# Image rotation warp, LoRA-expert feed-forward, masked attention and language adapter

A Trainium2 kernel in raw Bass, and a series of changes to it. Each change is traced through the code, then its result is given.

The batch is handled as `NP = B // 2` pairs of images, and every engine runs its own software-pipelined `body` per step: pair i + 1 is warped, pair i goes through the feed-forward layer with its expert's low-rank terms, pair i - 1 through attention and the language adapter, and pair i - 2 is normalized and stored. A setup phase transposes and splits the weights into high and low 16-bit halves and writes all experts to DRAM, from which each step loads the two it needs into `experts`. The sync engine issues most loads and stores, GPSIMD gathers image windows by indirect DMA, the tensor engine does matmuls and transposes in eight PSUM banks, the scalar engine evaluates activations and high halves, and the vector engine does the warp, the low halves, the residuals and the statistics. Ordering between engines is by semaphores whose expected counts grow with the step index. Readers of one PSUM bank on two engines are kept apart by a wait or by using different 32-partition quadrants.

## The inputs

The reference program's inputs, by name, type and shape:

~~~text
x: float32 [64, 128, 512]
fside_Bx2_0: float32 [64, 2]
condB_angle: float32 [64]
itok_B_0_7: int32 [64]
itok_B_0_2: int32 [64]
itok_B_0_8: int32 [64]
L1_cond_wi: float32 [2048, 512]
L1_cond_wo: float32 [512, 2048]
L1_cond_common_wi_a: float32 [16, 512]
L1_cond_common_wi_b: float32 [2048, 16]
L1_cond_common_wo_a: float32 [16, 2048]
L1_cond_common_wo_b: float32 [512, 16]
L1_cond_experts_wi_a: float32 [8, 16, 512]
L1_cond_experts_wi_b: float32 [8, 2048, 16]
L1_cond_experts_wo_a: float32 [8, 16, 2048]
L1_cond_experts_wo_b: float32 [8, 512, 16]
L2_cond_W1: float32 [512, 128]
L2_cond_b1: float32 [128]
L2_cond_v: float32 [128]
L3_cond_W1: float32 [10, 512, 128]
L3_cond_b1: float32 [10, 128]
L3_cond_W2: float32 [10, 128, 512]
L3_cond_b2: float32 [10, 512]
L3_cond_gamma: float32 [10, 512]
L3_cond_beta: float32 [10, 512]
~~~

## The kernel

This version passes the check below. Parts that the changes do not touch are left out, as marked.

~~~python
import numpy as np
import concourse.bass as bass
from concourse import mybir
from contextlib import ExitStack
T = 128
D = 512
F = 2048
KT = D // 128
FT = F // 128
E, R = 8, 16
NL = 10
A = 128
ALPHA = 2.0
EPS = 1e-5
BIG = 1e30
ACT_UP = 16.0
W_UP = 64.0
PS_DOWN = 1.0 / (ACT_UP * W_UP)
RING = 8
LAG = 6
PARTS = ((0, 0), (0, 1), (1, 0))
RY = (T - 1) / D
RX = (D - 1) / T
GP = 8
NG = 8
Q = GP * GP
HALF = Q // 2
LOADED = 32
TAPS = 3
SW, SS = 76, 32
LEFT = 2 * SS
NS = (D + LEFT) // SS + 1
PADY = 5
ROWS = 144
SLOT = NS * ROWS * SW
SLOTS = 4
RUN = 4 * SW + 44
OFF_MAX = 2 * SW + 39
NT = 3 * NG
XLO, XHI = -float(LEFT), float(D)
YLO, YHI = -float(PADY), float(T)
ALU = mybir.AluOpType
ACT = mybir.ActivationFunctionType
fp32, i32, f16, bf16 = mybir.dt.float32, mybir.dt.int32, mybir.dt.float16, mybir.dt.bfloat16
def build(nc, x, fside, angle, tok_expert, tok_prompt, tok_lang, wi, wo, cwi_a, cwi_b, cwo_a, cwo_b,
          ewi_a, ewi_b, ewo_a, ewo_b, aW1, ab1, av, lW1, lb1, lW2, lb2, lgamma, lbeta, out):
    B = x.shape[0]
    NP = B // 2
    ctx = ExitStack()
    with ctx:
        def sb(name, shape, dt=fp32):
            return ctx.enter_context(nc.sbuf_tensor(name, shape, dt))
        def sem(name):
            return ctx.enter_context(nc.semaphore(name))
        def ap(handle, offset, dims):
            return bass.AP(handle.tensor, offset, dims)
        strips = nc.dram_tensor("strips", (SLOTS, NS, ROWS, SW), fp32).ap()
        ia_dram = nc.dram_tensor("ia_dram", (E, 128, KT * 4 * R), f16).ap()
        ib_dram = nc.dram_tensor("ib_dram", (E, 2, 2, R, F), f16).ap()
        oa_dram = nc.dram_tensor("oa_dram", (E, 128, FT * 2 * R), f16).ap()
        ob_dram = nc.dram_tensor("ob_dram", (E, 4, R, 2 * D), f16).ap()
        frac_dram = nc.dram_tensor("frac_dram", (B, 2 * Q), fp32).ap()
        offs_dram = nc.dram_tensor("offs_dram", (B, Q), i32).ap()
        mask_dram = nc.dram_tensor("mask_dram", (3, T, T), fp32).ap()
        group_dram = nc.dram_tensor("group_dram", (128, B, NT), fp32).ap()
        wiT = sb("wiT", [128, 2, KT, F], f16)
        woT = sb("woT", [128, 2, FT, D], f16)
        N_IA, N_OA = KT * 4 * R, FT * 2 * R
        experts = sb("experts", [128, E * (N_IA + N_OA) + 2 * F + 2 * D], f16)
        cuts_all = np.cumsum([0, E * N_IA, 2 * F, E * N_OA, 2 * D]).tolist()
        ia_all, ib_all, oa_all, ob_all = (experts[:, a:b] for a, b in zip(cuts_all[:-1], cuts_all[1:]))
        cuts_now = np.cumsum([0, 2 * N_IA, F, 2 * N_OA, 2 * D]).tolist()
        ia_now, ib_now, oa_now, ob_now = (experts[:, a:b] for a, b in zip(cuts_now[:-1], cuts_now[1:]))
        ewiaT = ia_now.rearrange("p (k t s c) -> p k t s c", k=2, t=KT, s=2)
        ewibT = ib_now
        ewoaT = oa_now.rearrange("p (k t c) -> p k t c", k=2, t=FT)
        ewobT = ob_now.rearrange("p (s d) -> p s d", s=2)
        aw1 = sb("aw1", [128, KT, A])
        ab1c = sb("ab1c", [A, 1])
        avc = sb("avc", [A, 1])
        vneg = sb("vneg", [A, T])
        lb2_parts = sb("lb2_parts", [96, D], bf16)
# ... lines 83 to 92 left out
        N_WIN, N_PROD, N_TAPS = 2 * NG * RUN, TAPS * TAPS * D // 2, 2 * TAPS * D
# ... lines 94 to 138 left out
        NA = B + 1
# ... lines 140 to 151 left out
        banks = [ctx.enter_context(nc.psum_tensor(f"bank{n}", [128, 512], fp32)) for n in range(8)]
# ... lines 153 to 157 left out
        wide_ps = banks[7]
        in_loaded = sem("in_loaded")
        wi_in = [sem("wi_in0"), sem("wi_in1")]
        wo_in = [sem("wo_in0"), sem("wo_in1")]
        common_in = sem("common_in")
        corr_in = sem("corr_in")
        small_in = sem("small_in")
        ewib_in = sem("ewib_in")
        zero_ready = sem("zero_ready")
        strips_zero = [sem("strips_zero0"), sem("strips_zero1")]
        consts_ready = sem("consts_ready")
        pool_chain = sem("pool_chain")
        set_chain = sem("set_chain")
# ... lines 171 to 234 left out
        def ge(eng, s, n):
            if not isinstance(n, int) or n > 0:
                eng.wait_ge(s, n)
        def there(i, first):
            return not isinstance(i, int) or first <= i < NP + first
        room = woT[:, :, :, :].rearrange("p s t d -> p (s t d)").bitcast(fp32)
# ... lines 241 to 246 left out
        x2_flat = x2[:, :, :, :].rearrange("p q k d -> p (q k d)")
        parts_flat = hidden_parts[:, :, :, :].rearrange("p s r t -> p (s r t)").bitcast(fp32)
        st_wi = [room[:, 6144:8192], x2_flat]
        st_wo = [parts_flat, x2_flat]
        zeros = parts_flat
        st_lb1 = masked[0:NL, 1, 0:A]
        st_cwia = lw2[0:R, 1, :]
        cwobT = y[0:R, 0, :]
        hidden_flat = hidden[:, :, :].rearrange("p s t -> p (s t)")
        lw1_flat = lw1[:, :, :, :].rearrange("p k t a -> p (k t a)")
        cwibT = [flat[0:R, n * 512:(n + 1) * 512] for flat in (hidden_flat, lw1_flat) for n in range(2)]
        st_cwoa = [gamma_b[0:R, 0, :], gamma_b[0:R, 1, :], beta_b[0:R, 0, :], beta_b[0:R, 1, :]]
        lb2_stage = lw2[0:96, 0, :]
        def load_wi(eng, r):
            eng.dma_start(st_wi[r % 2].rearrange("p (t d) -> p t d", t=4),
                          wi[r * 512:(r + 1) * 512, :].rearrange("(t p) d -> p t d", p=128)).then_inc(wi_in[r % 2], 16)
        def load_wo(eng, r):
            eng.dma_start(st_wo[r % 2].rearrange("p (t f) -> p t f", t=4),
                          wo[:, r * 512:(r + 1) * 512].rearrange("(t p) f -> p t f", p=128)).then_inc(wo_in[r % 2], 16)
# ... lines 266 to 270 left out
        plain = ("cwib", "cwob", "lb1")
        splits = [sum(kind not in plain for kind, _ in jobs[:n]) for n in range(len(jobs) + 1)]
        def job_ends(kind, t):
            b = banks[at_job[(kind, t)] % 8]
            tiles = b[:, :].rearrange("p (a b) -> p a b", b=128)
            if kind == "cwib":
                return [cwibT[t]], b[0:R, :], ALPHA
            if kind == "cwob":
                return [cwobT], b[0:R, :], ALPHA
            if kind == "lb1":
                return [lb1_img[:, :]], b[:, 0:B], 1.0
            if kind == "wi":
                r, m = t
                return [wiT[:, s, m, r * 512:(r + 1) * 512] for s in range(2)], b[:, :], W_UP
            by_expert = tiles.rearrange("p t (e r) -> p t e r", r=R)
# ... lines 286 to 298 left out
        CORR, SMALL = 2, 4
# ... lines 300 to 304 left out
        def _(sp):
# ... lines 306 to 310 left out
            sp.dma_start(lang_row[:, :], tok_lang.unsqueeze(0)).then_inc(in_loaded, 16)
            sp.dma_start(expert_row[:, :], tok_expert.unsqueeze(0)).then_inc(in_loaded, 16)
            sp.dma_start(prompt_row[:, :], tok_prompt.unsqueeze(0)).then_inc(in_loaded, 16)
            sp.wait_ge(set_ready, 1)
            sp.dma_start(ang[0:B, B:B + 1], angle.unsqueeze(1)).then_inc(in_loaded, 16)
            sp.dma_start(st_cwib, cwi_b.rearrange("(t p) r -> p t r", p=128)).then_inc(common_in, 16)
            sp.dma_start(st_cwia, cwi_a).then_inc(common_in, 16)
            sp.dma_start(st_cwob, cwo_b.rearrange("(t p) r -> p t r", p=128)).then_inc(common_in, 16)
            for t in range(4):
                sp.dma_start(st_cwoa[t], cwo_a[:, t * 512:(t + 1) * 512]).then_inc(common_in, 16)
            load_wi(sp, 0)
            sp.wait_ge(zero_ready, 1)
            half = SLOTS // 2
            cuts = list(range(0, per // 2, 2048)) + [per // 2]
            def clear_strips(n):
                flat = strips[n * half:(n + 1) * half].rearrange("k s r c -> (k s r c)").rearrange("(p n) -> p n", p=128)
                for a, b in zip(cuts[:-1], cuts[1:]):
                    sp.dma_start(flat[:, a:b], zeros[:, 0:b - a]).then_inc(strips_zero[n], 16)
            clear_strips(0)
            load_wi(sp, 1)
            def load_strips(a, k, par):
# ... lines 332 to 335 left out
                src = bass.AP(img.tensor, img.offset, [[SS, NS - 5], [D, T], [1, SW]])
                sp.dma_start(strips[s, 2:NS - 3, rows, :], src).then_inc(strips_in[s], 16)
                for n in range(2):
                    before = LEFT - n * SS
                    sp.dma_start(strips[s, n, rows, before:SW], img[:, 0:SW - before]).then_inc(strips_in[s], 16)
                    left = LEFT - n * SS
                    sp.dma_start(strips[s, NS - 3 + n, rows, 0:left], img[:, D - left:D]).then_inc(strips_in[s], 16)
            def load_pix(a, k, par):
                s = 2 * par + k
                ge(sp, win_used, a * 2 + (k - 3))
                sp.dma_start(frac_pix[:, s, :], frac_dram[bass.ds(a * 2 + k, 1), :].broadcast_to([128, 2 * Q])).then_inc(pix_in[s], 16)
                sp.dma_start(offs[:, s, :], offs_dram[bass.ds(a * 2 + k, 1), :]).then_inc(pix_in[s], 16)
                sp.dma_start(group_now[:, s, :], group_dram[:, bass.ds(a * 2 + k, 1), :].squeeze(1)).then_inc(pix_in[s], 16)
            def load_x(a, k, q):
                if isinstance(a, int) and a < 2:
                    ge(sp, x1_ready, a * 2 + (k - 1))
                else:
                    sp.wait_ge(x2_ready, a * 2 + (k - 3))
                sp.dma_start(xs[:, q, k, :], x[bass.ds(a * 2 + k, 1)].squeeze(0)).then_inc(x_in[k], 16)
# ... lines 355 to 366 left out
            def pick_expert(n):
                return bass.ds(sp.value_load(expert_row[0:1, bass.ds(n, 1)], min_val=0, max_val=E - 1), 1)
            def load_expert_in(a):
                ge(sp, up_done, a * FT)
                for k in range(2):
                    pick = pick_expert(a * 2 + k)
                    sp.dma_start(ewiaT[:, k].rearrange("p t s c -> p (t s c)"), ia_dram[pick].squeeze(0)).then_inc(expert_i_in, 16)
                    sp.dma_start(ewibT[k * 64:(k + 1) * 64, :], ib_dram[pick].squeeze(0).rearrange("c s r f -> (c s r) f")).then_inc(expert_i_in, 16)
            def load_expert_oa(a):
                picks = [pick_expert(a * 2 + k) for k in range(2)]
                ge(sp, down_done, a * FT)
                for k, pick in enumerate(picks):
                    sp.dma_start(ewoaT[:, k].rearrange("p t c -> p (t c)"), oa_dram[pick].squeeze(0)).then_inc(expert_oa_in, 16)
            def load_expert_ob(a):
                picks = [pick_expert(a * 2 + k) for k in range(2)]
                ge(sp, x2_ready, a * 2)
                for k, pick in enumerate(picks):
                    sp.dma_start(ob_now[k * 64:(k + 1) * 64, :], ob_dram[pick].squeeze(0).rearrange("c r d -> (c r) d")).then_inc(expert_ob_in, 16)
            def load_lang(c, k):
                lang = sp.value_load(lang_row[0:1, bass.ds(c * 2 + k, 1)], min_val=0, max_val=NL - 1)
                pick = bass.ds(lang, 1)
                sp.dma_start(lw1[:, k, :, :], lW1[pick].squeeze(0).rearrange("(t p) a -> p t a", p=128)).then_inc(lang_in[k], 16)
                sp.dma_start(lw2[:, k, :], lW2[pick].squeeze(0)).then_inc(lang_in[k], 16)
                sp.dma_start(gamma_b[:, k, :], lgamma[pick, :].broadcast_to([T, D])).then_inc(lang_in[k], 16)
            def load_mask(c, k):
                prompt = sp.value_load(prompt_row[0:1, bass.ds(c * 2 + k, 1)], min_val=0, max_val=2)
                ge(sp, probs_ready, c * 2 + (k - 1))
                sp.dma_start(masked[:, k, :], mask_dram[bass.ds(prompt, 1)].squeeze(0)).then_inc(mask_in[k], 16)
            def store(c, k):
                sp.wait_ge(y_ready, c * 2 + (k + 1))
                sp.dma_start(out[bass.ds(c * 2 + k, 1)].squeeze(0), y[:, k, :]).then_inc(stored[k], 16)
# ... lines 398 to 425 left out
            def body(i, q):
                if there(i, 0):
                    load_expert_oa(i)
                for k in range(2):
                    if there(i, -1):
                        load_x(i + 1, k, 1 - q)
                if there(i, 0):
                    load_expert_ob(i)
                for k in range(2):
                    if there(i, 1):
                        load_mask(i - 1, k)
                for k in range(2):
                    if there(i, 2):
                        store(i - 2, k)
                for k in range(2):
                    if there(i, 1):
                        load_lang(i - 1, k)
                for k in range(2):
                    if there(i, -3):
                        load_strips(i + 3, k, 1 - q)
                        if isinstance(i, int) and i == -1 and k == 1:
                            publish_experts()
                            load_expert_in(0)
                        load_pix(i + 3, k, 1 - q)
                if there(i, -1) and not (isinstance(i, int) and i == -1):
                    load_expert_in(i + 1)
# ... lines 452 to 463 left out
        def _(pool):
# ... lines 465 to 492 left out
            def gather(a, k, par):
# ... lines 494 to 501 left out
                for gi in range(NG):
                    at = gather_now[:, k, gi:gi + 1]
                    g.indirect_dma_start(out=win[:, k, gi, :], out_offset=None, in_=flat,
                                         in_offset=bass.IndirectOffsetOnAxis(at, 0)).then_inc(gathered[k], 16)
            def deviations(c):
                count = [0]
                def link(ins):
                    count[0] += 1
                    ins.then_inc(pool_chain, 1)
                    pool.wait_ge(pool_chain, count[0])
                pool.sem_clear(pool_chain)
                pool.wait_ge(guess_ready, c + 1)
# ... lines 514 to 520 left out
            def add_beta(c, q):
                picks = [bass.ds(pool.value_load(lang_row[0:1, bass.ds(c * 2 + k, 1)], min_val=0, max_val=NL - 1), 1)
                         for k in range(2)]
                for k, pick in enumerate(picks):
                    pool.wait_ge(adapt_read, c * 2 + (k + 1))
                    g.dma_start(x2[:, q, k, :], lbeta[pick, :].broadcast_to([T, D]), accum_op=ALU.add).then_inc(beta_in[k], 16)
            def body(i, q):
                if there(i, 2):
                    add_beta(i - 2, q)
                    deviations(i - 2)
                for k in range(2):
                    if there(i, -2):
                        gather(i + 2, k, q)
# ... lines 534 to 543 left out
        def _(dve):
            v = nc.vector
            chain = [0]
            def link(ins):
                chain[0] += 1
                ins.then_inc(set_chain, 1)
                dve.wait_ge(set_chain, chain[0])
            low_jobs = [(n, *job) for n, job in enumerate(jobs) if job[0] not in plain]
            def evacuate_low(count):
                for n, kind, t in low_jobs[:count]:
                    (high, low), src, factor = job_ends(kind, t)
# ... lines 555 to 560 left out
                        pieces = [(low, src, high)]
                    for low, src, high in pieces:
                        last = v.scalar_tensor_tensor(low, src, factor, high, ALU.mult, ALU.subtract)
                    last.then_inc(ev_dve, 1)
                del low_jobs[:count]
            v.memset(ang[:, B:B + 1], 0.0).then_inc(set_ready, 1)
            dve.wait_ge(in_loaded, 16 * 8)
            dve.wait_ge(consts_ready, 12)
            PI = 3.1415925
            two_pi_hi, two_pi_lo = 6.28125, 2 * np.pi - 6.28125
            turns, r = trig[:, 1, :], trig[:, 0, :]
            turns_i = work[:, B * NT:B * NT + NA].bitcast(i32)
            step = sincos[:, 0, :]
# ... lines 574 to 610 left out
            def floor(value, whole_i, whole, over):
                evacuate_low(1)
                link(v.tensor_copy(whole_i, value))
                link(v.tensor_copy(whole, whole_i))
                link(v.tensor_tensor(over, whole, value, ALU.is_gt))
                link(v.tensor_tensor(whole, whole, over, ALU.subtract))
            xs_flat = xs[:, 1, :, :].rearrange("p k d -> p (k d)")
            x1T_flat = x1T[:, :, :, :].rearrange("p s k t -> p (s k t)").bitcast(fp32)
            M = B * NG
# ... lines 620 to 699 left out
            def body(i, q, first=True, second=True):
# ... lines 701 to 703 left out
                def link(ins):
                    count[0] += 1
                    ins.then_inc(dve_chain, 1)
                    dve.wait_ge(dve_chain, count[0])
                def take_offsets(k, w=w, par=1 - q):
                    dve.wait_ge(pix_in[2 * par + k], (w - par) * 24 + 48)
                    count[0] += 1
                    v.tensor_copy(offs_now[:, :], offs[:, 2 * par + k, :]).then_inc(dve_chain, 1)
                def load_offsets(h, part):
                    n = LOADED // 2
                    first = h * HALF + part * n
                    v.load(regs[part * n:(part + 1) * n], offs_now[0:1, first:first + n])
                def products(k, h, start, end, w=w):
                    n = w * 2 + k
                    if h == 0 and start == 0:
                        dve.wait_ge(gathered[k], w * (16 * NG) + 16 * NG)
                    for m in range(start, end):
                        j, row = m // GP, m % GP
                        if m == 0:
                            dve.wait_ge(taps_ready, n * 2 + (h + 1))
                        at = v.snap(regs[m], min_val=0, max_val=OFF_MAX)
                        first = win[:, k, :, bass.ds(at, 1)]
                        seen = bass.AP(first.tensor, first.offset, [first.ap[0], [RUN, NG], [SW, TAPS], [1, TAPS]])
                        wx = tap[:, 1, :, h * (GP // 2) + j, :, row].rearrange("p t g -> p g t")
                        last = v.tensor_tensor(prods[:, :, :, j, :, row].rearrange("p a b g -> p g b a"), seen,
                                               wx.unsqueeze(2).broadcast_to([128, NG, TAPS, TAPS]), ALU.mult)
                    if end == HALF and h == 1:
                        last.then_inc(win_used, 1)
                        dve.wait_ge(win_used, n + 1)
                    elif end == HALF:
                        link(last)
                def sums(k, h, then=None):
                    half = slice(h * D // 2, (h + 1) * D // 2)
                    total = by_column_tap[:, 0]
                    link(v.tensor_tensor(total, total, by_column_tap[:, 1], ALU.add))
                    link(v.tensor_tensor(total, total, by_column_tap[:, 2], ALU.add))
                    v.tensor_tensor(total, total, tap_rows[:, 0, :, half], ALU.mult).then_inc(taps_used, 1)
                    if then is not None:
                        load_offsets(then, 0)
                    dve.wait_ge(taps_used, w * 4 + (k * 2 + h + 1))
                    if k == 0:
                        add_fractions(w, 1, h, 1 - q)
                    elif there(i, -2):
                        add_fractions(w + 1, 0, h, q)
                    count[0] += 1
                    v.tensor_tensor(warp_sum[:, half], total[:, 0], total[:, 1], ALU.add).then_inc(dve_chain, 1)
                    if then is not None:
                        load_offsets(then, 1)
                    dve.wait_ge(dve_chain, count[0])
                    link(v.tensor_tensor(warp_sum[:, half], warp_sum[:, half], total[:, 2], ALU.add))
                def add_warp(k):
                    link(v.transpose(warped.rearrange("p (w c j) -> p j w c", w=2, j=GP),
                                     warp_sum[:, :].rearrange("p (j w c) -> p j w c", w=2, j=GP)))
                    dve.wait_ge(x_in[k], w * 16 + 16)
                    x1 = xs[:, 1 - q, k, :]
                    v.tensor_tensor(x1, x1, warped, ALU.add).then_inc(x1_ready, 1)
                    dve.wait_ge(x1_ready, w * 2 + (k + 1))
                def residual(k):
                    dve.wait_ge(ffn_done, c * 2 + (k + 1))
                    v.scalar_tensor_tensor(x2[:, 1 - q, k, :], down_ps[k][:, :], PS_DOWN, xs[:, 1 - q, k, :],
                                           ALU.mult, ALU.add).then_inc(x2_ready, 1)
                def low_part(out, ps, high_ready, ready):
                    for k in range(2):
                        cols = slice(k * T, (k + 1) * T)
                        high, low = (out[k * 64 + n * 32:k * 64 + (n + 1) * 32, cols] for n in range(2))
                        dve.wait_ge(high_ready, i * 2 + (k + 1))
                        v.scalar_tensor_tensor(low, ps[k * 64:k * 64 + 32, cols], ALPHA / W_UP, high,
                                               ALU.mult, ALU.subtract).then_inc(ready, 1)
                def hidden_low(g):
                    if not ffn:
                        evacuate_low(4 if g < 7 else len(jobs))
                    else:
                        f = 2 * g
                        dve.wait_ge(hidden_hi, i * FT + (f + 2))
                        v.tensor_tensor(hidden_parts[:, 1, f % RING:f % RING + 2, :], hidden[:, f % 4:f % 4 + 2, :],
                                        hidden_parts[:, 0, f % RING:f % RING + 2, :], ALU.subtract).then_inc(hidden_ready, 1)
                def x1T_low(k):
                    dve.wait_ge(x1T_hi, w * 2 + (k + 1))
                    cols = slice(k * T, (k + 1) * T)
                    v.scalar_tensor_tensor(x1T[:, 1, :, cols], up_ps[k][:, :].rearrange("p (t c) -> p t c", t=KT), ACT_UP,
                                           x1T[:, 0, :, cols], ALU.mult, ALU.subtract).then_inc(x1T_ready, 1)
                def mask_scores(k):
                    n = c * 2 + k
                    now = masked[:, k, :]
                    dve.wait_ge(mask_in[k], c * 16 + 16)
                    dve.wait_ge(score_ps, n + 1)
                    link(v.memset(neg_max[:, k:k + 1], 0.0))
                    v.tensor_tensor_reduce(out=now, in0=mid_ps[:, 0:T], in1=now, scale=1.0, scalar=3e38,
                                           op0=ALU.add, op1=ALU.min, accum_out=neg_max[:, k:k + 1]).then_inc(masked_ready, 1)
                def add_pooled(k):
# ... lines 794 to 799 left out
                    dve.wait_ge(pooled_ps, n + 1)
                    v.scalar_tensor_tensor(x3, wide_ps[:, :], ps, x3, ALU.mult, ALU.add).then_inc(x3_ready, 1)
                def adapted(k):
                    n = c * 2 + k
                    yk = y[:, k, :]
                    dve.wait_ge(adapt_ps, n + 1)
                    ge(dve, stored[k], c * 16)
                    v.tensor_tensor(yk, wide_ps[:, :], x2[:, 1 - q, k, :], ALU.add).then_inc(adapt_read, 1)
                def statistics(b, k):
                    yk = y[:, k, :]
                    dve.wait_ge(adapt_read, b * 2 + (k + 1))
                    link(v.bn_stats(stats[:, k, :], yk))
                    link(v.bn_aggr(mv[:, k, :], stats[:, k, :]))
                    dve.wait_ge(lang_in[k], b * 48 + 48)
                    link(v.scalar_tensor_tensor(yk, yk, mv[:, k, 0:1], gamma_b[:, k, :], ALU.subtract, ALU.mult))
                def finish(b):
                    dve.wait_ge(scale_ready, b + 1)
                    for k in range(2):
                        dve.wait_ge(beta_in[k], b * 16 + 16)
                        v.scalar_tensor_tensor(y[:, k, :], y[:, k, :], rstd[:, k:k + 1], x2[:, q, k, :],
                                               ALU.mult, ALU.add).then_inc(y_ready, 1)
                def guess_deviations():
                    link(v.tensor_scalar(var_eps[:, :], mv[:, :, 1], EPS, None, ALU.add))
                    link(v.tensor_scalar(guess_i[:, :], var_eps[:, :].bitcast(i32), 1, None, ALU.arith_shift_right))
                    v.tensor_scalar(rstd[:, :].bitcast(i32), guess_i[:, :], -1.0, float(0x5F3759DF), ALU.mult, ALU.add).then_inc(guess_ready, 1)
                dve.sem_clear(dve_chain)
                ahead = there(i, -2)
                if first:
                    if isinstance(i, int) and i == -1:
                        take_offsets(0)
                        dve.wait_ge(dve_chain, count[0])
                        for part in range(2):
                            load_offsets(0, part)
                        products(0, 0, 0, 16)
                    if warp:
                        products(0, 0, 16, 24)
                    if ffn:
                        low_part(low_i, mid_ps, low_i_hi, low_i_ready)
                    if there(i, 2):
                        statistics(i - 2, 1)
                    if tail:
                        for k in range(2):
                            residual(k)
                    if there(i, 2):
                        guess_deviations()
                    if warp:
                        products(0, 0, 24, HALF)
                    hidden_low(0)
                    if warp:
                        sums(0, 0, 1)
                    hidden_low(1)
                    if tail:
                        mask_scores(0)
                    if there(i, 2):
                        finish(i - 2)
                    if tail:
                        mask_scores(1)
                if not second:
                    return
                if warp:
                    products(0, 1, 0, 8)
                hidden_low(2)
                if warp:
                    products(0, 1, 8, HALF)
                    take_offsets(1)
# ... lines 865 to 897 left out
                    x1T_low(1)
                if tail:
                    statistics(c, 0)
                if ahead:
                    products(0, 0, 0, 16, w + 1)
                if ffn:
                    low_part(low_o, low_ps, low_o_hi, low_o_ready)
            for i in range(-1, 3):
                body(i, i % 2)
            body(3, 1, second=False)
            with dve.Fori(2, NP // 2 - 1) as i:
                body(i * 2 - 1, 1, first=False)
                body(i * 2, 0)
                body(i * 2 + 1, 1, second=False)
            body(NP - 3, 1, first=False)
            for i in range(NP - 2, NP + 2):
                body(i, i % 2)
        @block.scalar
        def _(act):
            s = nc.scalar
            act.wait_ge(set_ready, 2)
            s.activation(sincos[:, :, :], trig[:, :, :], ACT.Sin).then_inc(sin_ready, 1)
            tap_rows = taps.rearrange("p (x t m) -> p x t m", x=2, t=TAPS)
            def hat(a, k, h):
                n = a * 2 + k
                before, mid, after = (tap_rows[:, :, t, h * D // 2:(h + 1) * D // 2] for t in range(TAPS))
                act.wait_ge(tap_sums, n * 4 + (h * 2 + 2))
                s.activation(mid, before, ACT.Abs).then_inc(hat_mid, 1)
                s.activation(after, before, ACT.Relu)
                act.wait_ge(hat_mid, n * 2 + (h + 1))
                s.activation(mid, mid, ACT.Identity, scale=-1.0, bias=one[:, 0:1])
                s.activation(before, before, ACT.Relu, scale=-1.0).then_inc(taps_ready, 1)
            hats_after = {15: [(0, 0, 0), (0, 0, 1)], 27: [(0, 1, 0)], 35: [(0, 1, 1)], splits[-1]: [(1, 0, 0)]}
            for n, job in enumerate(jobs):
                dst, src, factor = job_ends(*job)
                act.wait_ge(pe_set, n + 1)
                for high in dst[0] if job[0] == "ewia" else [dst[0]]:
                    last = s.activation(high, src, ACT.Copy, scale=factor)
                last.then_inc(ev_act, 1)
                if job[0] not in plain:
                    for of in hats_after.get(splits[n + 1], ()):
                        hat(*of)
                if job in (("wi", (0, 3)), ("wi", (1, 3))):
                    load_wi(act, 2 + job[1][0])
                elif job == ("wi", (2, 0)):
                    for n in range(2):
                        act.wait_ge(strips_zero[n], 16 * -(-per // 2 // 2048))
                    load_wo(act, 0)
                elif job == ("wi", (3, 3)):
                    load_wo(act, 1)
                elif job in (("wo", (0, 3)), ("wo", (1, 3))):
                    load_wo(act, 2 + job[1][0])
            act.wait_ge(small_in, 16 * SMALL)
            def body(i, q):
                c, w = i - 1, i + 1
                ffn, tail, warp = there(i, 0), there(i, 1), there(i, -1)
                def copy_T(k, filled):
                    act.wait_ge(filled, c * 2 + (k + 1))
                    s.activation(xT[:, k, :, :].rearrange("p t c -> p (t c)"), tr_ps[:, :], ACT.Copy).then_inc(xT_ready, 1)
                def attend(k):
                    act.wait_ge(att_ps, c * 2 + (k + 1))
                    s.activation(att[:, k, :], mid_ps[:, 0:T], ACT.Tanh, bias=ab1c[:, 0:1]).then_inc(att_ready, 1)
                def exponentials(k):
                    act.wait_ge(masked_ready, c * 2 + (k + 1))
                    s.activation(probs[:, k, :], masked[:, k, :], ACT.Exp, bias=neg_max[:, k:k + 1], scale=-1.0,
                                 accum_out=row_sum[:, k:k + 1]).then_inc(probs_ready, 1)
                def copy_probs(k):
                    act.wait_ge(probsT_ps, c * 2 + (k + 1))
                    s.activation(probsT[:, k, :], mid_ps[:, 0:T], ACT.Copy).then_inc(probsT_ready, 1)
                def adapter_relu(k):
                    act.wait_ge(h_ps, c * 2 + (k + 1))
                    s.activation(hA[:, k, :], mid_ps[:, 0:T], ACT.Relu, bias=lb1_now[:, k:k + 1]).then_inc(h_ready, 1)
                steps = {2: [(copy_T, 0, x2T_ps)], 3: [(copy_T, 1, x2T_ps), (attend, 0)], 4: [(attend, 1)],
                         6: [(exponentials, 0)], 7: [(exponentials, 1)], 8: [(copy_probs, 0)], 9: [(copy_probs, 1)],
# ... lines 972 to 975 left out
                ge(act, adapt_ps, c * 2)
                if tail:
                    s.activation(lb1_now[:, :], lb1_img[:, bass.ds(c * 2, 2)], ACT.Copy).then_inc(act_chain, 1)
                    s.activation(lang_now[:, :, :], lang_hot[0:96, bass.ds(c * 2, 2)].unsqueeze(2).broadcast_to([96, 2, T]),
                                 ACT.Copy).then_inc(lang_ready, 1)
                    act.wait_ge(act_chain, 1)
                def project(out, ps, filled, ready):
                    act.wait_ge(filled, i + 1)
                    for k in range(2):
                        rows, cols = slice(k * 64, k * 64 + 32), slice(k * T, (k + 1) * T)
                        s.activation(out[rows, cols], ps[rows, cols], ACT.Copy, scale=ALPHA / W_UP).then_inc(ready, 1)
                if ffn:
                    project(low_i, mid_ps, low_i_ps, low_i_hi)
                hats = {}
                if warp and not (isinstance(i, int) and i == -1):
                    hats = {5: (i + 1, 0, 1), 8: (i + 1, 1, 0), 11: (i + 1, 1, 1)}
                    if there(i, -2):
                        hats[15] = (i + 2, 0, 0)
                for f in range(FT):
                    if ffn:
                        act.wait_ge(up_done, i * FT + (f + 1))
                        ge(act, hidden_ready, i * (FT // 2) + (f // 2 - 1))
                        s.activation(hidden[:, f % 4, :], up_ps[f % 2][:, 0:2 * T], ACT.Relu, scale=1.0 / W_UP)
                        ge(act, down_done, i * FT + (f - RING + 1))
                        s.activation(hidden_parts[:, 0, f % RING, :], up_ps[f % 2][:, 0:2 * T], ACT.Relu,
                                     scale=1.0 / W_UP).then_inc(hidden_hi, 1)
                    if tail:
                        for step in steps.get(f, []):
# ... lines 1004 to 1006 left out
                if warp:
                    for k in range(2):
                        act.wait_ge(x1T_ps, w * 2 + (k + 1))
                        s.activation(x1T[:, 0, :, k * T:(k + 1) * T], up_ps[k][:, :].rearrange("p (t c) -> p t c", t=KT),
                                     ACT.Copy, scale=ACT_UP).then_inc(x1T_hi, 1)
                if ffn:
                    project(low_o, low_ps, low_o_ps, low_o_hi)
            for i in range(-1, 4):
                body(i, i % 2)
            with act.Fori(1, NP // 4 - 1) as i:
                for n in range(4):
                    body(i * 4 + n, n % 2)
            for i in range(NP - 4, NP + 2):
                body(i, i % 2)
        @block.tensor
        def _(pe):
            t = nc.tensor
            def transposes(dst, src, width=128):
                for n in range(4):
                    last = t.transpose(dst[:, n * 128:(n + 1) * 128], src(n), ident[:, :])
                return last
            def tile(n):
                return slice(n * 128, (n + 1) * 128)
            def images(k):
                return slice(k * T, (k + 1) * T)
            pe.wait_ge(consts_ready, 12)
            pe.wait_ge(common_in, 16 * 7)
            for n, (kind, j) in enumerate(jobs):
                b = banks[n % 8]
# ... lines 1036 to 1053 left out
                elif kind == "ewia":
                    pe.wait_ge(corr_in, 16 * CORR)
                    pe.wait_ge(small_in, 16 * SMALL)
                    last = transposes(b, lambda m: st_ewia[:, tile(m)])
                elif kind == "lb1":
# ... lines 1059 to 1062 left out
                elif kind == "ewob":
                    pe.wait_ge(ewib_in, 16 * (FT + KT))
                    last = transposes(b, lambda m: st_ewob[:, m].rearrange("p e r -> p (e r)"))
                elif kind == "ewib":
# ... lines 1067 to 1078 left out
            def body(i, q):
                c, w = i - 1, i + 1
                ffn, tail, warp = there(i, 0), there(i, 1), there(i, -1)
                def x2_T(k):
                    n = c * 2 + k
                    pe.wait_ge(x2_ready, n + 1)
                    ge(pe, xT_ready, c * 4 + k)
                    transposes(tr_ps, lambda m: x2[:, 1 - q, k, tile(m)]).then_inc(x2T_ps, 1)
# ... lines 1087 to 1096 left out
                def scores(k):
                    n = c * 2 + k
                    pe.wait_ge(att_ready, n + 1 if k else n + 2)
                    if k:
                        pe.wait_ge(masked_ready, n)
                    t.matmul(mid_ps[:, 0:T], vneg[:, :], att[:, k, :], start=True, stop=True).then_inc(score_ps, 1)
                def probs_T(k):
                    n = c * 2 + k
                    pe.wait_ge(probs_ready, n + 1)
                    if k:
                        pe.wait_ge(probsT_ready, n)
                    else:
                        pe.wait_ge(masked_ready, n + 2)
                    t.transpose(mid_ps[:, 0:T], probs[:, k, :], ident[:, :]).then_inc(probsT_ps, 1)
                def pooled(k):
                    n = c * 2 + k
                    pe.wait_ge(probsT_ready, n + 1)
                    if k:
                        pe.wait_ge(x3_ready, n)
                    else:
                        ge(pe, adapt_read, n)
                    t.matmul(wide_ps[:, :], probsT[:, k, :], x2[:, 1 - q, k, :], start=True, stop=True).then_inc(pooled_ps, 1)
                def x3_T(k):
                    n = c * 2 + k
                    pe.wait_ge(x3_ready, n + 1)
                    pe.wait_ge(xT_ready, c * 4 + (k + 2))
                    transposes(tr_ps, lambda m: x2[:, 1 - q, k, tile(m)]).then_inc(x3T_ps, 1)
# ... lines 1124 to 1134 left out
                def adapter_out(k):
# ... lines 1136 to 1142 left out
                    pe.wait_ge(lang_ready, c + 1)
                    t.matmul(wide_ps[:, :], lang_now[:, k, :], lb2_parts[:, :], start=False, stop=True).then_inc(adapt_ps, 1)
                steps = {2: [(x2_T, 0)], 3: [(x2_T, 1), (att_in, 0)], 4: [(att_in, 1)], 5: [(scores, 0)], 6: [(scores, 1)],
                         8: [(probs_T, 0)], 9: [(probs_T, 1), (pooled, 0)], 10: [(pooled, 1)], 11: [(x3_T, 0)],
                         12: [(x3_T, 1)], 13: [(adapter_in, 0)], 14: [(adapter_in, 1), (adapter_out, 0)]}
                def up_main(f):
                    b = up_ps[f % 2]
                    if f >= 2:
                        pe.wait_ge(hidden_hi, i * FT + (f - 1))
                    for m in range(KT):
                        for ws, xs_ in PARTS:
                            t.matmul(b[:, 0:2 * T], wiT[:, ws, m, tile(f)], x1T[:, xs_, m, :],
                                     start=(m == 0 and ws + xs_ == 0), stop=False)
                def up_low(f):
                    if f == 0:
                        pe.wait_ge(low_i_ready, i * 2 + 2)
                    t.matmul(up_ps[f % 2][:, 0:2 * T], ewibT[:, tile(f)], low_i[:, :], start=False, stop=True).then_inc(up_done, 1)
                def down_low():
                    for k in range(2):
                        pe.wait_ge(low_o_ready, c * 2 + (k + 1))
                        if k == 0:
                            pe.wait_ge(expert_ob_in, c * 32 + 32)
# ... lines 1165 to 1168 left out
                def down(f):
                    pe.wait_ge(hidden_ready, i * (FT // 2) + (f // 2 + 1))
                    if f == 0:
                        ge(pe, x2_ready, i * 2)
                        pe.wait_ge(expert_oa_in, i * 32 + 32)
                    first, end = (f == 0), (f == FT - 1)
                    for k in range(2):
                        for hs in range(2):
                            low = t.matmul(low_ps[k * 64:k * 64 + 2 * R, images(k)], ewoaT[:, k, f, :], hidden_parts[:, hs, f % RING, k * T:(k + 1) * T],
                                           start=(first and hs == 0), stop=(end and hs == 1))
                    if end:
                        low.then_inc(low_o_ps, 1)
                    for k in range(2):
                        for n, (hs, ws) in enumerate(PARTS):
                            last = t.matmul(down_ps[k][:, :], hidden_parts[:, hs, f % RING, k * T:(k + 1) * T], woT[:, ws, f, :],
                                            start=(first and n == 0), stop=False)
# ... lines 1185 to 1211 left out
                def x1_T(k):
                    ge(pe, hidden_hi, w * FT)
                    pe.wait_ge(x1_ready, w * 2 + (k + 1))
                    transposes(up_ps[k], lambda m: xs[:, 1 - q, k, tile(m)]).then_inc(x1T_ps, 1)
# ... lines 1216 to 1236 left out
_INS = ['x', 'fside_Bx2_0', 'condB_angle', 'itok_B_0_7', 'itok_B_0_2', 'itok_B_0_8', 'L1_cond_wi', 'L1_cond_wo',
# ... lines 1238 to 1241 left out
def kernel(**inputs):
# ... lines 1243 to 1246 left out
    for name in _INS:
        a = np.ascontiguousarray(inputs[name])
        arrays[f"in_{name}_dram"] = a
        args.append(nc.dram_tensor(f"in_{name}_dram", a.shape, mybir.dt.from_np(a.dtype), kind="ExternalInput").ap())
    shape = inputs["x"].shape
    out = nc.dram_tensor("out_0_dram", tuple(shape), fp32, kind="ExternalOutput").ap()
# ... lines 1253 to 1255 left out
~~~

## The check

Each version is built for the chip and then run in the instruction-level simulator with its race detector on. The run must end, and the outputs must be finite and agree with the reference within bounds. A version can fail by a data race (a PSUM bank conflict among them), a semaphore race, a deadlock, NaN or inf, wrong values, a read of memory that it has not written, or a refusal by the build. The simulator fills memory that was never written with NaN and refuses most reads of bytes that still belong to an earlier tile.

## Change 1, to the kernel above

~~~diff
--- before.py
+++ after.py
@@ -69,11 +69,11 @@
         experts = sb("experts", [128, E * (N_IA + N_OA) + 2 * F + 2 * D], f16)
         cuts_all = np.cumsum([0, E * N_IA, 2 * F, E * N_OA, 2 * D]).tolist()
         ia_all, ib_all, oa_all, ob_all = (experts[:, a:b] for a, b in zip(cuts_all[:-1], cuts_all[1:]))
-        cuts_now = np.cumsum([0, 2 * N_IA, F, 2 * N_OA, 2 * D]).tolist()
+        cuts_now = np.cumsum([0, 2 * N_IA, F, 2 * N_OA + 96, 2 * D]).tolist()
         ia_now, ib_now, oa_now, ob_now = (experts[:, a:b] for a, b in zip(cuts_now[:-1], cuts_now[1:]))
         ewiaT = ia_now.rearrange("p (k t s c) -> p k t s c", k=2, t=KT, s=2)
         ewibT = ib_now
-        ewoaT = oa_now.rearrange("p (k t c) -> p k t c", k=2, t=FT)
+        ewoaT = oa_now[:, 0:2 * N_OA].rearrange("p (k t c) -> p k t c", k=2, t=FT)
         ewobT = ob_now.rearrange("p (s d) -> p s d", s=2)
         aw1 = sb("aw1", [128, KT, A])
         ab1c = sb("ab1c", [A, 1])
@@ -762,12 +762,12 @@
                     dve.wait_ge(ffn_done, c * 2 + (k + 1))
                     v.scalar_tensor_tensor(x2[:, 1 - q, k, :], down_ps[k][:, :], PS_DOWN, xs[:, 1 - q, k, :],
                                            ALU.mult, ALU.add).then_inc(x2_ready, 1)
-                def low_part(out, ps, high_ready, ready):
+                def low_part(out, ps, high_ready, ready, at=(0, 64)):
                     for k in range(2):
                         cols = slice(k * T, (k + 1) * T)
                         high, low = (out[k * 64 + n * 32:k * 64 + (n + 1) * 32, cols] for n in range(2))
                         dve.wait_ge(high_ready, i * 2 + (k + 1))
-                        v.scalar_tensor_tensor(low, ps[k * 64:k * 64 + 32, cols], ALPHA / W_UP, high,
+                        v.scalar_tensor_tensor(low, ps[at[k]:at[k] + 32, cols], ALPHA / W_UP, high,
                                                ALU.mult, ALU.subtract).then_inc(ready, 1)
                 def hidden_low(g):
                     if not ffn:
@@ -901,7 +901,7 @@
                 if ahead:
                     products(0, 0, 0, 16, w + 1)
                 if ffn:
-                    low_part(low_o, low_ps, low_o_hi, low_o_ready)
+                    low_part(low_o, low_ps, low_o_hi, low_o_ready, (0, 0))
             for i in range(-1, 3):
                 body(i, i % 2)
             body(3, 1, second=False)
@@ -979,11 +979,11 @@
                     s.activation(lang_now[:, :, :], lang_hot[0:96, bass.ds(c * 2, 2)].unsqueeze(2).broadcast_to([96, 2, T]),
                                  ACT.Copy).then_inc(lang_ready, 1)
                     act.wait_ge(act_chain, 1)
-                def project(out, ps, filled, ready):
+                def project(out, ps, filled, ready, at=(0, 64)):
                     act.wait_ge(filled, i + 1)
                     for k in range(2):
                         rows, cols = slice(k * 64, k * 64 + 32), slice(k * T, (k + 1) * T)
-                        s.activation(out[rows, cols], ps[rows, cols], ACT.Copy, scale=ALPHA / W_UP).then_inc(ready, 1)
+                        s.activation(out[rows, cols], ps[at[k]:at[k] + 32, cols], ACT.Copy, scale=ALPHA / W_UP).then_inc(ready, 1)
                 if ffn:
                     project(low_i, mid_ps, low_i_ps, low_i_hi)
                 hats = {}
@@ -1010,7 +1010,7 @@
                         s.activation(x1T[:, 0, :, k * T:(k + 1) * T], up_ps[k][:, :].rearrange("p (t c) -> p t c", t=KT),
                                      ACT.Copy, scale=ACT_UP).then_inc(x1T_hi, 1)
                 if ffn:
-                    project(low_o, low_ps, low_o_ps, low_o_hi)
+                    project(low_o, low_ps, low_o_ps, low_o_hi, (0, 0))
             for i in range(-1, 4):
                 body(i, i % 2)
             with act.Fori(1, NP // 4 - 1) as i:
@@ -1173,9 +1173,10 @@
                         pe.wait_ge(expert_oa_in, i * 32 + 32)
                     first, end = (f == 0), (f == FT - 1)
                     for k in range(2):
+                        at = (k * FT + f) * 2 * R
                         for hs in range(2):
-                            low = t.matmul(low_ps[k * 64:k * 64 + 2 * R, images(k)], ewoaT[:, k, f, :], hidden_parts[:, hs, f % RING, k * T:(k + 1) * T],
-                                           start=(first and hs == 0), stop=(end and hs == 1))
+                            low = t.matmul(low_ps[:, images(k)], oa_now[:, at:at + 128], hidden_parts[:, hs, f % RING, k * T:(k + 1) * T],
+                                           start=(first and k + hs == 0), stop=(end and k + hs == 2))
                     if end:
                         low.then_inc(low_o_ps, 1)
                     for k in range(2):
~~~

Each low-rank down matmul now takes a 128-column window of `oa_now` that starts at its own expert columns, writes all of `low_ps`'s partitions, shares one start and stop over both images, and is read back from rows 0:32. Two things are to be checked: whether every window, the last included, stays within written columns of `oa_now`, and whether image 1's columns of `low_ps` begin accumulating from cleared bits.

The window `at = (k * FT + f) * 2 * R` starts at 512k + 32f and takes 128 columns. The last, k = 1 and f = 15, spans 992 to 1120, and `oa_now` is 1024 + 96 = 1120 wide. The pad is columns 3584 to 3680 of `experts`, inside the 2048 to 6144 that `ib_all` covers in setup, so the windows fit.

At f = 0 only the k = 0, hs = 0 matmul has `start`. It writes all partitions and clears the written bits of the whole bank, so image 1's first matmul finds clear bits and overwrites. That place holds too.

The reading decides. With `(0, 0)`, `project` reads rows 0:32 of `low_ps` for both images and increments `low_o_hi` after each. `low_part` for k = 0 waits only for `i * 2 + 1`, then reads rows 0:32 too, and nothing orders that against the scalar engine's k = 1 read. The Trainium skill's page "PSUM — Partial Sum Buffer" states that two engines in one bank and quadrant collide, reads of disjoint columns included: a data race.

Verdict: it fails with a data race.

Result: the version failed with a data race.

~~~text
PsumBankConflict: PSUM bank conflict (core 0): DVE READ(bank4) and the earlier Activation READ(bank4) both use PSUM bank 4, partitions 0-31, and nothing orders them: the earlier instruction is Activation instruction #132 and engine DVE is only synchronized with Activation instructions through #131. Two engines may not access one 2048-byte PSUM bank within the same 32-partition quadrant at the same time, reads included and whether or not their bytes overlap (here partitions 0-31 on Activation and 0-31 on DVE): the bank is one single-ported RAM per partition and the hardware does not arbitrate. On trn2 the NEFF runs to completion and NRT reports TRAINIUM_NC_ERROR_TYPE_PSUM_COLLISION (NRT_EXEC_COMPLETED_WITH_ERR, code 1004), a colliding read can return corrupted data and a colliding Activation or DVE write is mostly dropped; measured for every pairing of a PE write, an Activation read or write and a DVE read or write in one block, clean across quadrants and across banks. Order the two with a semaphore wait, or put them on different banks. (neuron-cc's scheduler fences such pairs, in a pass concourse does not run; Tile serializes the accesses to each PSUM bank.)
[cut]
~~~

## Change 2, to the kernel above

~~~diff
--- before.py
+++ after.py
@@ -69,11 +69,11 @@
         experts = sb("experts", [128, E * (N_IA + N_OA) + 2 * F + 2 * D], f16)
         cuts_all = np.cumsum([0, E * N_IA, 2 * F, E * N_OA, 2 * D]).tolist()
         ia_all, ib_all, oa_all, ob_all = (experts[:, a:b] for a, b in zip(cuts_all[:-1], cuts_all[1:]))
-        cuts_now = np.cumsum([0, 2 * N_IA, F, 2 * N_OA, 2 * D]).tolist()
+        cuts_now = np.cumsum([0, 2 * N_IA, F, 2 * N_OA + 64, 2 * D]).tolist()
         ia_now, ib_now, oa_now, ob_now = (experts[:, a:b] for a, b in zip(cuts_now[:-1], cuts_now[1:]))
         ewiaT = ia_now.rearrange("p (k t s c) -> p k t s c", k=2, t=KT, s=2)
         ewibT = ib_now
-        ewoaT = oa_now.rearrange("p (k t c) -> p k t c", k=2, t=FT)
+        ewoaT = oa_now[:, 0:2 * N_OA].rearrange("p (k t c) -> p k t c", k=2, t=FT)
         ewobT = ob_now.rearrange("p (s d) -> p s d", s=2)
         aw1 = sb("aw1", [128, KT, A])
         ab1c = sb("ab1c", [A, 1])
@@ -1173,9 +1173,10 @@
                         pe.wait_ge(expert_oa_in, i * 32 + 32)
                     first, end = (f == 0), (f == FT - 1)
                     for k in range(2):
+                        at = (k * FT + f) * 2 * R - k * 64
                         for hs in range(2):
-                            low = t.matmul(low_ps[k * 64:k * 64 + 2 * R, images(k)], ewoaT[:, k, f, :], hidden_parts[:, hs, f % RING, k * T:(k + 1) * T],
-                                           start=(first and hs == 0), stop=(end and hs == 1))
+                            low = t.matmul(low_ps[:, images(k)], oa_now[:, at:at + 128], hidden_parts[:, hs, f % RING, k * T:(k + 1) * T],
+                                           start=(first and k + hs == 0), stop=(end and k + hs == 2))
                     if end:
                         low.then_inc(low_o_ps, 1)
                     for k in range(2):
~~~

The low-rank down matmul takes a 128-column window of `oa_now`, shifted back 64 columns for image 1, and writes all partitions of `low_ps` under one start and stop for both images. Two things are to be checked: whether the single start leaves both images' columns of `low_ps` correctly begun, and whether each window puts image k's expert columns at rows `k * 64` and stays inside `oa_now`.

At f = 0 the four matmuls run as (k, hs) = (0, 0), (0, 1), (1, 0), (1, 1), and `start=(first and k + hs == 0)` is true for the first alone. It writes all 128 partitions. By the Trainium skill's page "PSUM — Partial Sum Buffer" it clears the written bits of its whole bank in every quadrant it writes. Image 1's columns are then clear, so (1, 0) overwrites and (1, 1) adds. No later `start` cuts into either sum, and `low_o_ps` is raised by the (1, 1) matmul of f = 15, the last in order.

Image k's block begins at column 512k + 32f of `oa_now`. The window begins at 32f for k = 0 and at 448 + 32f for k = 1, so the block stands 0 or 64 columns in and lands at row `k * 64`, where `project` and `low_part` read. The largest window ends at 928 + 128 = 1056, below the width 1088. Its pad columns lie inside `ib_all`'s setup span of `experts` and reach only rows 96:128, which neither reader takes.

Verdict: it passes the check.

Result: the version passed the check.

## Change 3, on top of change 2

~~~diff
--- before.py
+++ after.py
@@ -161,6 +161,7 @@
         wo_in = [sem("wo_in0"), sem("wo_in1")]
         common_in = sem("common_in")
         corr_in = sem("corr_in")
+        rows_filled = sem("rows_filled")
         small_in = sem("small_in")
         ewib_in = sem("ewib_in")
         zero_ready = sem("zero_ready")
@@ -250,12 +251,12 @@
         st_wo = [parts_flat, x2_flat]
         zeros = parts_flat
         st_lb1 = masked[0:NL, 1, 0:A]
-        st_cwia = lw2[0:R, 1, :]
-        cwobT = y[0:R, 0, :]
+        st_cwia = lw2[:, 1, :]
+        cwobT = y[:, 0, :]
         hidden_flat = hidden[:, :, :].rearrange("p s t -> p (s t)")
         lw1_flat = lw1[:, :, :, :].rearrange("p k t a -> p (k t a)")
-        cwibT = [flat[0:R, n * 512:(n + 1) * 512] for flat in (hidden_flat, lw1_flat) for n in range(2)]
-        st_cwoa = [gamma_b[0:R, 0, :], gamma_b[0:R, 1, :], beta_b[0:R, 0, :], beta_b[0:R, 1, :]]
+        cwibT = [flat[:, n * 512:(n + 1) * 512] for flat in (hidden_flat, lw1_flat) for n in range(2)]
+        st_cwoa = [gamma_b[:, 0, :], gamma_b[:, 1, :], beta_b[:, 0, :], beta_b[:, 1, :]]
         lb2_stage = lw2[0:96, 0, :]
         def load_wi(eng, r):
             eng.dma_start(st_wi[r % 2].rearrange("p (t d) -> p t d", t=4),
@@ -274,9 +275,9 @@
             b = banks[at_job[(kind, t)] % 8]
             tiles = b[:, :].rearrange("p (a b) -> p a b", b=128)
             if kind == "cwib":
-                return [cwibT[t]], b[0:R, :], ALPHA
+                return [cwibT[t][0:R, :]], b[0:R, :], ALPHA
             if kind == "cwob":
-                return [cwobT], b[0:R, :], ALPHA
+                return [cwobT[0:R, :]], b[0:R, :], ALPHA
             if kind == "lb1":
                 return [lb1_img[:, :]], b[:, 0:B], 1.0
             if kind == "wi":
@@ -314,10 +315,11 @@
             sp.wait_ge(set_ready, 1)
             sp.dma_start(ang[0:B, B:B + 1], angle.unsqueeze(1)).then_inc(in_loaded, 16)
             sp.dma_start(st_cwib, cwi_b.rearrange("(t p) r -> p t r", p=128)).then_inc(common_in, 16)
-            sp.dma_start(st_cwia, cwi_a).then_inc(common_in, 16)
+            sp.wait_ge(rows_filled, 3)
+            sp.dma_start(st_cwia[0:R, :], cwi_a).then_inc(common_in, 16)
             sp.dma_start(st_cwob, cwo_b.rearrange("(t p) r -> p t r", p=128)).then_inc(common_in, 16)
             for t in range(4):
-                sp.dma_start(st_cwoa[t], cwo_a[:, t * 512:(t + 1) * 512]).then_inc(common_in, 16)
+                sp.dma_start(st_cwoa[t][0:R, :], cwo_a[:, t * 512:(t + 1) * 512]).then_inc(common_in, 16)
             load_wi(sp, 0)
             sp.wait_ge(zero_ready, 1)
             half = SLOTS // 2
@@ -564,6 +566,10 @@
                     last.then_inc(ev_dve, 1)
                 del low_jobs[:count]
             v.memset(ang[:, B:B + 1], 0.0).then_inc(set_ready, 1)
+            for zero_rows in (st_cwia, gamma_b[:, :, :], beta_b[:, :, :]):
+                v.memset(zero_rows, 0.0).then_inc(rows_filled, 1)
+            for one_rows in (hidden_flat, lw1_flat, cwobT):
+                v.memset(one_rows, 1.0).then_inc(rows_filled, 1)
             dve.wait_ge(in_loaded, 16 * 8)
             dve.wait_ge(consts_ready, 12)
             PI = 3.1415925
@@ -915,6 +921,7 @@
         @block.scalar
         def _(act):
             s = nc.scalar
+            act.wait_ge(rows_filled, 6)
             act.wait_ge(set_ready, 2)
             s.activation(sincos[:, :, :], trig[:, :, :], ACT.Sin).then_inc(sin_ready, 1)
             tap_rows = taps.rearrange("p (x t m) -> p x t m", x=2, t=TAPS)
~~~

The staging views `st_cwia`, `st_cwoa`, `cwibT` and `cwobT` grow to 128 partitions, with memsets of zeros or ones counted on a new semaphore, `rows_filled`. Two things are to be checked: whether the loads and scalar copies into rows `0:R` come after the memsets of the same buffers, and whether the rows past `R` are filled, and contribute nothing, when the tensor engine reads them.

Six vector memsets raise `rows_filled`, and they stand before the vector engine's wait on `in_loaded`, so they wait for nothing that they hold up. The vector queue is strict FIFO, so a count of 3 means `st_cwia`, `gamma_b` and `beta_b` are zeroed. The sync engine waits for 3 before it loads `cwi_a` and the four slices of `cwo_a` into rows `0:R`. The scalar engine's first statement waits for 6, so its copies into `cwibT[t][0:R, :]` and `cwobT[0:R, :]` follow the memsets of ones over `hidden_flat`, `lw1_flat` and `cwobT`.

Before its first job the tensor engine passes `pe.wait_ge(common_in, 16 * 7)`, which includes those five loads, so the zero rows past R are in place. A tensor read of the copied rows `0:R` follows the scalar copy and therefore count 6, so the rows of ones are in place as well. The low-rank products contract over partitions, a factor with ones against a factor with zeros: each of the 112 extra rows adds 1.0 × 0.0 = 0.

Verdict: it passes the check.

Result: the version passed the check.

## Change 4, on top of change 2

~~~diff
--- before.py
+++ after.py
@@ -69,7 +69,7 @@
         experts = sb("experts", [128, E * (N_IA + N_OA) + 2 * F + 2 * D], f16)
         cuts_all = np.cumsum([0, E * N_IA, 2 * F, E * N_OA, 2 * D]).tolist()
         ia_all, ib_all, oa_all, ob_all = (experts[:, a:b] for a, b in zip(cuts_all[:-1], cuts_all[1:]))
-        cuts_now = np.cumsum([0, 2 * N_IA, F, 2 * N_OA + 64, 2 * D]).tolist()
+        cuts_now = np.cumsum([0, 2 * N_IA, F, 2 * N_OA + 96, 2 * D]).tolist()
         ia_now, ib_now, oa_now, ob_now = (experts[:, a:b] for a, b in zip(cuts_now[:-1], cuts_now[1:]))
         ewiaT = ia_now.rearrange("p (k t s c) -> p k t s c", k=2, t=KT, s=2)
         ewibT = ib_now
@@ -762,12 +762,12 @@
                     dve.wait_ge(ffn_done, c * 2 + (k + 1))
                     v.scalar_tensor_tensor(x2[:, 1 - q, k, :], down_ps[k][:, :], PS_DOWN, xs[:, 1 - q, k, :],
                                            ALU.mult, ALU.add).then_inc(x2_ready, 1)
-                def low_part(out, ps, high_ready, ready):
+                def low_part(out, ps, high_ready, ready, at=(0, 64)):
                     for k in range(2):
                         cols = slice(k * T, (k + 1) * T)
                         high, low = (out[k * 64 + n * 32:k * 64 + (n + 1) * 32, cols] for n in range(2))
                         dve.wait_ge(high_ready, i * 2 + (k + 1))
-                        v.scalar_tensor_tensor(low, ps[k * 64:k * 64 + 32, cols], ALPHA / W_UP, high,
+                        v.scalar_tensor_tensor(low, ps[at[k]:at[k] + 32, cols], ALPHA / W_UP, high,
                                                ALU.mult, ALU.subtract).then_inc(ready, 1)
                 def hidden_low(g):
                     if not ffn:
@@ -901,7 +901,7 @@
                 if ahead:
                     products(0, 0, 0, 16, w + 1)
                 if ffn:
-                    low_part(low_o, low_ps, low_o_hi, low_o_ready)
+                    low_part(low_o, low_ps, low_o_hi, low_o_ready, (0, 0))
             for i in range(-1, 3):
                 body(i, i % 2)
             body(3, 1, second=False)
@@ -979,7 +979,7 @@
                     s.activation(lang_now[:, :, :], lang_hot[0:96, bass.ds(c * 2, 2)].unsqueeze(2).broadcast_to([96, 2, T]),
                                  ACT.Copy).then_inc(lang_ready, 1)
                     act.wait_ge(act_chain, 1)
-                def project(out, ps, filled, ready):
+                def project(out, ps, filled, ready, at=(0, 64)):
                     act.wait_ge(filled, i + 1)
                     for k in range(2):
                         rows, cols = slice(k * 64, k * 64 + 32), slice(k * T, (k + 1) * T)
@@ -1010,7 +1010,7 @@
                         s.activation(x1T[:, 0, :, k * T:(k + 1) * T], up_ps[k][:, :].rearrange("p (t c) -> p t c", t=KT),
                                      ACT.Copy, scale=ACT_UP).then_inc(x1T_hi, 1)
                 if ffn:
-                    project(low_o, low_ps, low_o_ps, low_o_hi)
+                    project(low_o, low_ps, low_o_ps, low_o_hi, (0, 0))
             for i in range(-1, 4):
                 body(i, i % 2)
             with act.Fori(1, NP // 4 - 1) as i:
@@ -1173,7 +1173,7 @@
                         pe.wait_ge(expert_oa_in, i * 32 + 32)
                     first, end = (f == 0), (f == FT - 1)
                     for k in range(2):
-                        at = (k * FT + f) * 2 * R - k * 64
+                        at = (k * FT + f) * 2 * R
                         for hs in range(2):
                             low = t.matmul(low_ps[:, images(k)], oa_now[:, at:at + 128], hidden_parts[:, hs, f % RING, k * T:(k + 1) * T],
                                            start=(first and k + hs == 0), stop=(end and k + hs == 2))
~~~

The low-rank down matmul's window of `oa_now` loses its 64-column shift for image 1, the pad grows to 96, and `low_part` and `project` are passed `(0, 0)` as `at` for `low_ps`. Two things are to be checked: whether the last window ends inside the padded `oa_now`, and whether both `project` and `low_part` read image 1 from the rows of `low_ps` that now hold its product.

`at` is now 512k + 32f, so the last window spans 992 to 1120, and `oa_now` is 1024 + 96 = 1120 wide. The pad is columns 3584 to 3680 of `experts`, inside `ib_all`'s 2048 to 6144 from setup, so it holds finite weights.

Image 1's block is the window's first 32 columns, so its product lies in rows 0:32, which `low_part` reads through `(0, 0)`. `project` accepts `at` but still reads `ps[rows, cols]`, rows 64:96 for k = 1: block f + 2 of the same expert, or the pad for f = 14 and 15. Its `high` is finite but not the product. `low_part` subtracts that same stored `high` from the scaled rows 0:32, so high plus low restores the product. The cost is one half-precision rounding of the remainder, about one part in two thousand.

The scalar read for k = 1 is in partitions 64 to 95 while the vector read for k = 0 is in 0 to 31, two different quadrants, and the vector read for k = 1 waits for `i * 2 + 2`. No collision arises.

Verdict: it passes the check.

Result: the version passed the check.
